# A change to a kernel

A Trainium2 kernel in raw Bass. Each change is traced through the code before it is run; then its result is given, and at the end why.

## The inputs

From the reference program:

~~~python
kernel_name = 'mk_conv_seq_d2_conv_nchw128_r2_482877'
~~~

The reference program's inputs, by name, type and shape:

~~~text
x: float32 [8, 64, 64, 64]
L0_conv_k_td: float32 [9, 64, 64]
L0_conv_k_dt: float32 [9, 64, 64]
L0_conv_k_lr: float32 [9, 64, 64]
L0_conv_k_rl: float32 [9, 64, 64]
L1_conv_gn1_w: float32 [64]
L1_conv_gn1_b: float32 [64]
L1_conv_w_qkv: float32 [384, 64]
L1_conv_w_out: float32 [64, 128]
L1_conv_gn2_w: float32 [64]
L1_conv_gn2_b: float32 [64]
~~~

## The kernel

This version passes the check below. Parts that the changes do not touch are left out, as marked.

~~~python
import numpy as np
import concourse.bass as bass
from concourse import mybir
from contextlib import ExitStack
F32 = mybir.dt.float32
F16 = mybir.dt.float16
ALU = mybir.AluOpType
ACT = mybir.ActivationFunctionType
B, C, H, W = 8, 64, 64, 64
KW = 9
P = 2 * C
J = W // 2
HALO = 2
TAPS = 2 * HALO + 1
ROW = B * J
STEPS = H - 1
GROUPS = 2
GB = B // GROUPS
SLOTS = 3
LOW_SCALE = 256.0
PROJ_SCALE = 2.0
BODY = 9
LONG_BODY = 21
RAW_ROWS = 7
RAW_SLOTS = 3
RAW_FIRST = 2
RAW_B = RAW_ROWS * W + 2
assert H == W and STEPS % BODY == 0 and LONG_BODY == RAW_ROWS * RAW_SLOTS and STEPS % LONG_BODY == 0
HEADS, DH = 4, 32
assert HEADS * DH == P
NW = W * J
CHUNK = 512
NCHUNK = NW // CHUNK
UNITS = 2 * NCHUNK
KBANKS = NW // 2 // P
EPS_GN, EPS_ATTN = 1e-5, 1e-6
SUBS = 4
SUB = CHUNK // SUBS
HALVES = slice(0, J // 2), slice(J // 2, J)
BLOCKS = STEPS // BODY
TAP_ORDER = (HALO, 0, 1, 3, 4)
def columns(d):
    off = d - HALO
    return slice(max(0, -off), J - max(0, off)), slice(max(0, off), J + min(0, off))
def constants():
    p = np.arange(P)
    head = p // DH
    group = (p % C) // 2
    row = np.arange(SUBS * DH)
    places = SUBS * head[:, None] + (row // DH)[None, :] == (row % DH)[None, :]
    return np.concatenate([np.eye(P), head[:, None] == head[None, :], (group[:, None] == group[None, :]) / 4.0,
                           places], axis=1).astype(np.float32)
def build(nc, x, k_td, k_dt, k_lr, k_rl, gn1_w, gn1_b, w_qkv, w_out, gn2_w, gn2_b, consts, out):
    with ExitStack() as ctx:
        def sb(name, shape, dt=F32):
            return ctx.enter_context(nc.sbuf_tensor(name, shape, dt))
        def sem(name):
            return ctx.enter_context(nc.semaphore(name))
        scan_rows = sb("scan_rows", [P, SLOTS * ROW + B * (W + 2)])
        state = scan_rows[:, 0:SLOTS * ROW].rearrange("p (s b j) -> p s b j", s=SLOTS, b=B)
        parts = sb("parts", [P, 4 * NW], F16)
        nw, nr = 4 * TAPS * P, SLOTS * B * J
        w_high, w_low = (parts[:, n * nw:(n + 1) * nw].rearrange("p (s t n) -> p s t n", s=4, t=TAPS) for n in range(2))
        high, low, high_down = (parts[:, 2 * nw + n * nr:2 * nw + (n + 1) * nr]
                                .rearrange("p (s b j) -> p s b j", s=SLOTS, b=B) for n in range(3))
        stacked = parts[:, :].rearrange("p (r d n) -> p r d n", r=2, d=2)
        rows_h = sb("rows_h", [P, H, B, J])
        cols_w = sb("cols_w", [P, W * B * J])
        bank = [ctx.enter_context(nc.psum_tensor(f"bank{n}", [P, 512], F32)) for n in range(8)]
        conv = ((bank[0], bank[4], bank[6]), (bank[1], bank[5], bank[7]))
        key_ps, tok_ps, acc_ps, query_ps, small_ps, out_ps = bank[0:2], bank[2], bank[3], bank[4:6], bank[6], bank[7]
        proj_ps = (out_ps, small_ps, out_ps, out_ps)
        conv_rows = [[c[:, 0:GB * J].rearrange("p (b j) -> p b j", b=GB) for c in conv[g]] for g in range(GROUPS)]
        cols = cols_w[:, :].rearrange("p (w b j) -> p w b j", w=W, b=B)
        raw = cols_w[:, 0:RAW_SLOTS * B * RAW_B].rearrange("p (s b e) -> p s b e", s=RAW_SLOTS, b=B)
        row0 = scan_rows[:, SLOTS * ROW:].rearrange("p (b w) -> p b w", b=B)
        flat_h = rows_h[:, :, :, :].rearrange("p h b j -> p (h b j)")
        qp = flat_h[:, 0:2 * UNITS * CHUNK].rearrange("p (r u n) -> p r u n", r=2, u=UNITS)
        recip_b = flat_h[:, 2 * UNITS * CHUNK:3 * UNITS * CHUNK].rearrange("p (u n) -> p u n", u=UNITS)
        proj = flat_h[:, 3 * UNITS * CHUNK:3 * UNITS * CHUNK + 2 * NW].rearrange("p (r n) -> p r n", r=2)
        yn = sb("yn", [P, 2, NW])
        wts = yn[:, :, :].rearrange("p r n -> p (r n)")[:, 0:4 * TAPS * P].rearrange("p (s t n) -> p s t n", s=4, t=TAPS)
        tok = sb("tok", [P, 2, 512])
        kp = sb("kp", [P, 4, 512])
        ex = sb("ex", [P, 4, 512])
        fin = sb("fin", [P, J, W])
        fin_last = flat_h[:, 2 * UNITS * CHUNK:2 * UNITS * CHUNK + J * W].rearrange("p (j w) -> p j w", j=J)
        cst = sb("cst", [P, 3 * P + SUBS * DH])
        ident, same_head, group_mean, head_of = (cst[:, 0:P], cst[:, P:2 * P], cst[:, 2 * P:3 * P],
                                                 cst[:, 3 * P:3 * P + SUBS * DH])
        ones = sb("ones", [P, DH])
        row_of_ones = sb("row_of_ones", [P, 512], F16)
        first_row = sb("first_row", [P, P], F16)
        minus_one = sb("minus_one", [P, 1])
        part = sb("part", [P, P])
        half = sb("half", [P, B])
        wl = sb("wl", [P, 3, 2, C])
        wol = sb("wol", [C, P])
        w_two = sb("w_two", [P, 2, P])
        w_two_high = sb("w_two_high", [P, 2, P], F16)
        w_two_low = sb("w_two_low", [P, 2, 2, P], F16)
        two_idents = sb("two_idents", [P, C], F16)
        w_v = sb("w_v", [P, P])
        w_o = sb("w_o", [P, C])
        norm = sb("norm", [P, 4])
        stats = tok[:, :, :].rearrange("p r n -> p (r n)")[:, 0:B * (2 * BLOCKS - 1) * 6]\
            .rearrange("p (b s k) -> p b s k", b=B, s=2 * BLOCKS - 1)
        agg = sb("agg", [P, B, 2])
# ... lines 109 to 125 left out
        zeroed = sem("zeroed")
        blanked, cleared = sem("blanked"), sem("cleared")
# ... lines 128 to 141 left out
        wt_done, wt_ready = sem("wt_done"), sem("wt_ready")
        stat_ready, stat_done = sem("stat_ready"), sem("stat_done")
        chain = sem("chain")
        high_part, low_part = sem("high_part"), sem("low_part")
        first_yn, first_high, first_low = sem("first_yn"), sem("first_high"), sem("first_low")
        yn_ready, tok_done, tok_ready = sem("yn_ready"), sem("tok_done"), sem("tok_ready")
        key_done, key_exp, kp_ready, acc_used = sem("key_done"), sem("key_exp"), sem("kp_ready"), sem("acc_used")
        query_done, query_exp, qp_ready = sem("query_done"), sem("query_exp"), sem("qp_ready")
# ... lines 150 to 157 left out
        affine_ready, affine_done, fin_ready = sem("affine_ready"), sem("affine_done"), sem("fin_ready")
        def at_least(eng, s, n):
            if not isinstance(n, int) or n > 0:
                eng.wait_ge(s, n)
        def settled(eng):
            eng.sem_inc(passed, 1)
        def load_weights(eng, s, k):
            for pi, po, tap, pair in ((0, 0, 0, 0), (1, 1, 0, 0), (1, 0, 1, 0), (0, 1, 1, 1)):
                n = TAPS - tap
                eng.dma_start(wts[pi * C:(pi + 1) * C, s, pair:pair + n, po * C:(po + 1) * C],
                              k[tap:KW:2, :, :].rearrange("t i o -> i t o")).then_inc(wts_loaded[s], 16)
        def split_weights(eng, k):
            eng.wait_ge(wts_loaded[k], 64)
            eng.wait_ge(blanked, 1)
            eng.tensor_copy(w_high[:, k], wts[:, k]).then_inc(w_high_ready[k], 1)
            eng.wait_ge(w_high_ready[k], 1)
            eng.tensor_tensor(wts[:, k], wts[:, k], w_high[:, k], ALU.subtract).then_inc(w_high_ready[k], 1)
            eng.wait_ge(w_high_ready[k], 2)
            eng.tensor_scalar(w_low[:, k], wts[:, k], LOW_SCALE, None, ALU.mult).then_inc(w_low_ready[k], 1)
        def small_step(b, n):
            if isinstance(b, int):
                return n + 1 if b == 1 else 6 * b - 8 + (n - 3 if b == B + 1 else n + 1)
            return b * 6 + (n - 7)
        def chunk_of(i):
            return slice(i * CHUNK, (i + 1) * CHUNK)
        def has_next(b, cur):
            return cur and not (isinstance(b, int) and b == B - 1)
        def low_of(eng, b, par, d, ready):
            at_least(eng, high_part, 2 * b + (d + 1))
            here, there = slice(d * C, (d + 1) * C), slice((1 - d) * C, (2 - d) * C)
            eng.tensor_tensor(stacked[there, par, d], yn[here, par], stacked[here, par, d], ALU.subtract)\
               .then_inc(ready, 1)
        def batches(eng, body):
            for b in (0, 1):
                body(b, b % 2, True, b >= 1, False)
            with eng.Fori(0, (B - 4) // 2) as n:
                for i in range(2):
                    body(n * 2 + (2 + i), i, True, True, True)
            for b in (B - 2, B - 1):
                body(b, b % 2, True, True, True)
            body(B, 0, False, True, True)
            body(B + 1, 1, False, False, True)
        def one_head(m, h):
            src = bounce[m, SUBS * h:SUBS * (h + 1), :]
            return bass.AP(tensor=src.tensor, offset=src.offset, ap=[[0, DH], [DH * SUB, UNITS // 2], [1, CHUNK]])
        bounce = nc.dram_tensor("bounce", (2, P, SUB), F32).ap()
        block = ctx.enter_context(nc.Block())
        @block.sync
        def _(sp):
            sp.dma_start(row0[0:C, :, 1:1 + W], x[:, :, 0, :].rearrange("b c w -> c b w")).then_inc(row0_loaded, 16)
            sp.dma_start(row0[C:P, :, 0:W], x[:, :, 0, :].rearrange("b c w -> c b w")).then_inc(row0_loaded, 16)
            def load_raw(n, first, last, loaded):
                s, h0 = n % RAW_SLOTS, 1 + n * RAW_ROWS
                for half in range(2):
                    at = 1 - half
                    sp.dma_start(raw[half * C:(half + 1) * C, s, :, at + first * W:at + last * W],
                                 x[:, :, h0 + first:h0 + last, :].rearrange("b c h w -> c b (h w)")).then_inc(loaded, 16)
            for n in range(STEPS // RAW_ROWS):
                s = n % RAW_SLOTS
# ... lines 217 to 234 left out
            def broadcast(c, m):
                at_least(sp, recip_ready, 2 * c + m + 1)
                settled(sp)
                at_least(sp, recip_sent[m], 64 * c)
                settled(sp)
                sp.dma_start(bounce[m], recip[:, m, :]).then_inc(bounced, 16)
                at_least(sp, bounced, 16 * (2 * c + m + 1))
                settled(sp)
                at_least(sp, normed, UNITS * c)
                for h in range(HEADS):
                    sp.dma_start(recip_b[h * DH:(h + 1) * DH, 4 * m:4 * m + 4, :], one_head(m, h))\
                      .then_inc(recip_sent[m], 16)
            def store(c, rows, fin=fin):
                for d in range(2):
                    dst = out[bass.ds(c, 1), :, :, :] if not isinstance(c, int) else out[c:c + 1]
                    dst = dst.rearrange("o c (j d) w -> d (o c) j w", d=2)[d]
                    sp.dma_start(dst[:, rows, :], fin[d * C:(d + 1) * C, rows, :]).then_inc(stored, 16)
# ... lines 252 to 268 left out
            for c in (B - 3, B - 2):
                sp.wait_ge(fin_ready, c + 2)
                store(c, slice(0, J))
            for h, rows in enumerate(HALVES):
                sp.wait_ge(fin_ready, B + 1 + h)
                store(B - 1, rows, fin_last)
            sp.wait_ge(stored, 1 + 32 * (B + 1))
        @block.gpsimd
        def _(pool):
            for count in (affine_ready, fin_ready, stored):
                pool.sem_inc(count, 1)
            nc.gpsimd.memset(ones[:], 1.0)
            nc.gpsimd.memset(row_of_ones[:], 1.0)
            nc.gpsimd.memset(first_row[:], 0.0).then_inc(cleared, 1)
            pool.wait_ge(cleared, 1)
            nc.gpsimd.memset(first_row[0:1, :], 1.0)
            nc.gpsimd.memset(minus_one[:], -1.0)
            nc.gpsimd.memset(part[:], 1.0 / DH)
            nc.gpsimd.memset(half[:], -0.5)
            nc.gpsimd.memset(w_two_low[:], 0.0).then_inc(zeroed, 1)
            for k in range(1, 4):
                split_weights(pool, k)
            pool.wait_ge(var_ready, 1)
            nc.gpsimd.tensor_tensor(scale1[:, :], dev[:, :], half[:, :], ALU.pow).then_inc(scale_ready, 1)
            pool.wait_ge(scale_ready, 1)
            nc.gpsimd.tensor_scalar(scale1[:, :], scale1[:, :], norm[:, 0:1], 1.0 / PROJ_SCALE, ALU.mult,
                                    ALU.mult).then_inc(scale_ready, 1)
            def normalise_units(b, par, m):
                at_least(pool, recip_sent[m], 64 * b)
                for u in range(4 * m, 4 * m + 4):
                    nc.gpsimd.tensor_tensor(qp[:, 1 - par, u, :], qp[:, 1 - par, u, :], recip_b[:, u, :],
                                            ALU.mult).then_inc(normed, 1)
            def iteration(b, par, cur, prev, pp):
                if cur and prev:
                    normalise_units(b, par, 0)
                if pp:
                    at_least(pool, small_read, small_step(b, 5))
                    nc.gpsimd.tensor_tensor(scale2[:, par:par + 1], dev2[:, 1:2], half[:, 0:1], ALU.pow)\
                        .then_inc(scale_ready, 1)
                    at_least(pool, scale_ready, 2 * b - 1)
                    settled(pool)
                    nc.gpsimd.tensor_scalar(scale2[:, par:par + 1], scale2[:, par:par + 1], norm[:, 2:3], None,
                                            ALU.mult).then_inc(scale_ready, 1)
                    at_least(pool, scale_ready, 2 * b)
                    settled(pool)
                    nc.gpsimd.tensor_scalar(shift2[:, par:par + 1], dev2[:, 3:4], scale2[:, par:par + 1],
                                            norm[:, 3:4], ALU.mult, ALU.add).then_inc(affine_ready, 1)
                if cur and prev:
                    normalise_units(b, par, 1)
                if pp and prev:
                    at_least(pool, affine_done, b - 1)
                    at_least(pool, stored, b * 32 - 63)
                    nc.gpsimd.tensor_tensor(
                        fin[:, :, :].rearrange("p j w -> p w j"),
                        proj[:, par, :].rearrange("p (w j) -> p w j", j=J),
                        cols[:, :, bass.ds(b - 2, 1), :].rearrange("p w o j -> p w (o j)"), ALU.add)\
                        .then_inc(fin_ready, 1)
            batches(pool, iteration)
        @block.tensor
        def _(pe):
            for k in range(4):
                rows = (1, 64, 128, 191)[k]
                pe.wait_ge(w_high_ready[k], 1)
                with pe.Fori(0, STEPS - BODY + 1, BODY) as s:
                    for u in range(BODY):
                        for g in range(GROUPS):
                            pe.wait_ge(high_ready[g], s + (rows + u))
                            for part_n, (rows_16, ready, w) in enumerate(
# ... lines 337 to 339 left out
                                if ready is not None:
                                    pe.wait_ge(ready[g], s + (rows + u))
                                for d in TAP_ORDER:
                                    to, of = columns(d)
                                    last = nc.tensor.matmul(conv_rows[g][u % SLOTS][:, :, to], w[:, k, d, :],
                                                            rows_16[:, u % SLOTS, g * GB:(g + 1) * GB, of],
                                                            start=part_n == 0 and d == HALO,
                                                            stop=part_n == 2 and d == TAP_ORDER[-1])
                            last.then_inc(conv_done[g], 1)
            pe.wait_ge(zeroed, 1)
            pe.wait_ge(consts_loaded, 16)
            pe.wait_ge(proj_loaded, 48)
            for n in range(3):
                nc.tensor.transpose(tok_ps[:, n * P:(n + 1) * P], wl[:, n].rearrange("p d c -> p (d c)"), ident)
            nc.tensor.transpose(acc_ps[:, 0:C], wol[:, :], cst[0:C, 0:C]).then_inc(wt_done, 1)
            for n, v in enumerate((agg[:, :, 0], spread[:, :])):
                pe.wait_ge(stat_ready, n + 1)
                nc.tensor.matmul(small_ps[:, n * B:(n + 1) * B], group_mean, v, start=True, stop=True)\
                    .then_inc(stat_done, 1)
            def token_major(b, par, i):
                first = isinstance(b, int) and b == 0
                if first and i == 0:
                    pe.wait_ge(wt_ready, 2)
                if first and i < NCHUNK - 1:
                    pe.wait_ge(first_low, 2 * i + 2)
                elif first or i == 0:
                    at_least(pe, low_part, 2 * (b + 1))
                at_least(pe, tok_ready, 4 * b + i)
                for n in range(4):
                    at = (4 * i + n) * P
                    for d in range(2):
                        t = nc.tensor.matmul(tok_ps[:, n * P + d * C:n * P + (d + 1) * C],
                                             stacked[:, par, d, at:at + P], two_idents[:, :], start=True, stop=True)
                t.then_inc(tok_done, 1)
            def keys(b, par, i):
                for m in (2 * i, 2 * i + 1):
                    at_least(pe, kp_ready, KBANKS * b + m - 1)
                    nc.tensor.matmul(key_ps[m % 2][:, :], first_row[:, :], row_of_ones[:, :], start=True, stop=False)
                    for n in range(2):
                        at = (2 * m + n) * P
                        for d in range(2):
                            for part_n, w in enumerate((w_two_high[:, 1], w_two_low[:, d, 1])):
                                k = nc.tensor.matmul(key_ps[m % 2][:, (2 * n + d) * P:(2 * n + d + 1) * P],
                                                     stacked[:, par, d, at:at + P], w,
                                                     start=False, stop=n == d == part_n == 1)
                    k.then_inc(key_done, 1)
            def queries(b, par, i):
                for d in range(2):
                    u = 2 * i + d
                    at_least(pe, qp_ready, UNITS * b + u - 1)
                    nc.tensor.matmul(query_ps[d][:, :], first_row[:, :], row_of_ones[:, :], start=True, stop=False)
                    for part_n, w in enumerate((w_two_high[:, 0], w_two_low[:, d, 0])):
                        q = nc.tensor.matmul(query_ps[d][:, :], w, stacked[:, par, d, i * CHUNK:(i + 1) * CHUNK],
                                             start=False, stop=part_n == 1)
                    q.then_inc(query_done, 1)
            def gather(b, i):
                at_least(pe, kp_ready, KBANKS * b + 2 * i + 2)
                at_least(pe, tok_ready, 4 * b + i + 1)
                if i == 0:
                    at_least(pe, acc_read, b)
                for n in range(4):
                    for d in range(2):
                        nc.tensor.matmul(acc_ps[d * C:(d + 1) * C, 0:P], tok[:, i % 2, n * P + d * C:n * P + (d + 1) * C],
                                         kp[:, (2 * i + n // 2) % 4, (n % 2) * 2 * P + d * P:(n % 2) * 2 * P + (d + 1) * P],
                                         start=i == 0 and n == 0, stop=i == 3 and n == 3, skip_group_check=True)
                for n in range(4):
                    last = nc.tensor.matmul(acc_ps[DH * n:DH * (n + 1), P:3 * P], ones[:, :],
                                            kp[:, (2 * i + n // 2) % 4, (n % 2) * 2 * P:(n % 2 + 1) * 2 * P],
                                            start=False, stop=i == 3, skip_group_check=True)
                last.then_inc(acc_used, 1)
            def small(b, n, prev):
                at_least(pe, small_read, small_step(b, n) - 1)
                if n == 0 or not prev and n == 4:
                    at_least(pe, proj_read, NCHUNK * (b - 2) + 2)
                if n == 0:
                    at_least(pe, acc_read, b)
                    for d in range(2):
                        nc.tensor.matmul(small_ps[:, 0:P], acc_s[:, d * P:(d + 1) * P], part[:, :],
                                         start=d == 0, stop=d == 1)
                    last = nc.tensor.matmul(small_ps[:, P:2 * P], w_v[:, :], acc_g[:, :], start=True, stop=True)
                if n == 2:
                    last = nc.tensor.matmul(small_ps[:, 0:C], kv[:, :], w_o[:, :], start=True, stop=True)
                if n >= 4:
                    at_least(pe, stat_ready, 2 * (b - 2) + n - 1)
                    last = nc.tensor.matmul(small_ps[:, 0:1], group_mean, agg2[:, 0:1] if n == 4 else dev2[:, 2:3],
                                            start=True, stop=True)
                last.then_inc(small_done, 1)
            def denominators(b, par, m):
                at_least(pe, small_read, small_step(b, 2 * m + 1) - 1)
                at_least(pe, qp_ready, UNITS * (b - 1) + 4 * m + 4)
                for s in range(SUBS):
                    for u in range(4):
                        last = nc.tensor.matmul(small_ps[DH * u:DH * (u + 1), 0:SUB], den_w[:, s * DH:(s + 1) * DH],
                                                qp[:, 1 - par, 4 * m + u, s * SUB:(s + 1) * SUB],
                                                start=s == 0, stop=s == SUBS - 1)
                last.then_inc(small_done, 1)
            def output(c, cpar, i):
                at_least(pe, proj_read, NCHUNK * c + (0, 0, 1, 3)[i])
                if isinstance(c, int) and c == B - 1:
                    pe.wait_ge(normed_last, 2 * i + 2)
                else:
                    at_least(pe, normed, UNITS * c + 2 * i + 2)
                for d in range(2):
                    last = nc.tensor.matmul(proj_ps[i][d * C:(d + 1) * C, :], mix[:, :],
                                            qp[:, cpar, 2 * i + d, :], start=True, stop=True)
                last.then_inc(proj_done, 1)
            def iteration(b, par, cur, prev, pp):
                for i in range(4):
                    if cur:
# ... lines 449 to 478 left out
        def _(dve):
            def row_low_part(slot, g, rows):
                gb = slice(g * GB, (g + 1) * GB)
                dve.wait_ge(row_ready[g], rows)
                nc.vector.tensor_tensor(low[:, slot, gb, :], state[:, slot, gb, :],
                                        high[:, slot, gb, :], ALU.subtract).then_inc(low_ready[g], 1)
            def start(g, rows, src):
                gb = slice(g * GB, (g + 1) * GB)
                nc.vector.tensor_copy(high[:, 0, gb, :], src).then_inc(high_ready[g], 1)
                nc.vector.tensor_copy(state[:, 0, gb, :], src).then_inc(row_ready[g], 1)
                row_low_part(0, g, rows)
            def step(u, g, rows, add, beside):
                slot = (u + 1) % SLOTS
                gb = slice(g * GB, (g + 1) * GB)
                for to, ready in ((high[:, slot, gb, :], high_ready), (state[:, slot, gb, :], row_ready)):
                    nc.vector.scalar_tensor_tensor(
                        out=to, in0=conv[g][u % SLOTS][:, 0:GB * J].rearrange("p (b j) -> p b j", b=GB), scalar=0.0, in1=add,
                        op0=ALU.max, op1=ALU.add).then_inc(ready[g], 1)
                beside(g)
                row_low_part(slot, g, rows)
# ... lines 499 to 541 left out
                        def stat(b, g):
                            first, count = ((0, BODY // 2), (BODY // 2, BODY - BODY // 2))[g]
                            nc.vector.bn_stats(stats[:, b, bass.ds(n * 2 + (g - 2), 1), :].rearrange("p o s -> p (o s)"),
                                               cols[:, bass.ds(n * -BODY + (W + first), count), b, :])
                        steps(n, stat)
            def link(ins, count):
                ins.then_inc(chain, 1)
                dve.wait_ge(chain, count)
# ... lines 550 to 552 left out
            for b in range(B):
                last = nc.vector.bn_stats(stats[:, b, 2 * BLOCKS - 2, :], cols[:, 0:W - (BLOCKS - 1) * BODY, b, :])
            link(last, 1)
            for b in range(B):
                last = nc.vector.bn_aggr(agg[:, b, :], stats[:, b, :, :].rearrange("p n s -> p (n s)"))
            last.then_inc(stat_ready, 1)
            dve.wait_ge(wt_ready, 1)
            for d in range(2):
                half_p = slice(d * C, (d + 1) * C)
                last = nc.vector.tensor_tensor(w_two_low[half_p, d], w_two[half_p], w_two_high[half_p], ALU.subtract)
            last.then_inc(wt_ready, 1)
            dve.wait_ge(stat_ready, 1)
            dve.wait_ge(stat_done, 1)
            mean1, var1 = small_ps[:, 0:B], small_ps[:, B:2 * B]
            link(nc.vector.scalar_tensor_tensor(out=dev[:, :], in0=mean1, scalar=-1.0, in1=agg[:, :, 0],
                                                op0=ALU.mult, op1=ALU.add), 2)
            link(nc.vector.tensor_tensor(dev[:, :], dev[:, :], dev[:, :], ALU.mult), 3)
# ... lines 570 to 576 left out
            def normalise(b, par):
                at_least(dve, query_done, UNITS * (b - 1))
                one = lambda v: v[:, bass.ds(b, 1)]
                nc.vector.tensor_scalar(yn[:, par, :].rearrange("p (w j) -> p w j", j=J),
                                        cols[:, :, bass.ds(b, 1), :].rearrange("p w o j -> p w (o j)"),
                                        one(scale1), one(shift1), ALU.mult, ALU.add).then_inc(yn_ready, 1)
            def keys(b, i):
                for m in (2 * i, 2 * i + 1):
                    at_least(dve, key_exp, KBANKS * b + m + 1)
                    at_least(dve, acc_used, 4 * b + m // 2 - 1)
                    nc.vector.scalar_tensor_tensor(out=kp[:, m % 4, :], in0=ex[:, m % 2, :], scalar=1.0,
                                                   in1=key_ps[m % 2][:, :], op0=ALU.min, op1=ALU.max)\
                        .then_inc(kp_ready, 1)
            def queries(b, par, i):
                for u in (2 * i, 2 * i + 1):
                    at_least(dve, query_exp, UNITS * b + u + 1)
                    at_least(dve, proj_done, NCHUNK * (b - 2) + i + 1)
                    nc.vector.scalar_tensor_tensor(out=qp[:, par, u, :], in0=ex[:, 2 + u % 2, :], scalar=1.0,
                                                   in1=query_ps[u % 2][:, :], op0=ALU.min, op1=ALU.max)\
                        .then_inc(qp_ready, 1)
            def small(b, n):
                at_least(dve, small_done, small_step(b, n))
                if n == 0:
                    nc.vector.tensor_tensor(den_w[:, :], small_ps[:, 0:P], head_of, ALU.mult)
                    nc.vector.tensor_tensor(kv[:, :], small_ps[:, P:2 * P], same_head, ALU.mult).then_inc(small_read, 1)
                if n == 2:
                    nc.vector.tensor_copy(mix[:, :], small_ps[:, 0:C]).then_inc(small_read, 1)
                if n == 4:
                    at_least(dve, affine_ready, b - 1)
                    mean2 = small_ps[:, 0:1]
                    nc.vector.tensor_scalar(dev2[:, 3:4], mean2, -1.0, None, ALU.mult)
                    nc.vector.scalar_tensor_tensor(out=dev2[:, 0:1], in0=mean2, scalar=-1.0, in1=agg2[:, 0:1],
                                                   op0=ALU.mult, op1=ALU.add).then_inc(small_read, 1)
                    at_least(dve, small_read, small_step(b, n))
                    nc.vector.tensor_scalar(dev2[:, 2:3], dev2[:, 0:1], dev2[:, 0:1], agg2[:, 1:2],
                                            ALU.mult, ALU.add).then_inc(stat_ready, 1)
                if n == 5:
                    nc.vector.tensor_scalar(dev2[:, 1:2], small_ps[:, 0:1], EPS_GN, None, ALU.add)\
                        .then_inc(small_read, 1)
                if n in (1, 3):
                    m = n // 2
                    at_least(dve, recip_ready, 2 * (b - 1) + m)
                    nc.vector.tensor_scalar(den[:, :], small_ps[:, 0:SUB], EPS_ATTN, None, ALU.add).then_inc(small_read, 1)
                    at_least(dve, small_read, small_step(b, n))
                    at_least(dve, bounced, 16 * (2 * (b - 2) + m + 1))
                    nc.vector.reciprocal(recip[:, m, :], den[:, :]).then_inc(recip_ready, 1)
            def output_stats(b, par, prev):
                for i in range(NCHUNK):
                    if i == 0 or not prev:
                        at_least(dve, proj_read, NCHUNK * (b - 1) if prev else NCHUNK * (b - 2) + i + 1)
                    last = nc.vector.bn_stats(stats2[:, i, :], proj[:, par, i * CHUNK:(i + 1) * CHUNK])
                last.then_inc(norm2, 1)
                at_least(dve, norm2, b - 1)
                settled(dve)
                nc.vector.bn_aggr(agg2[:, :], stats2[:, :, :].rearrange("p n s -> p (n s)")).then_inc(stat_ready, 1)
            def iteration(b, par, cur, prev, pp):
                for i in range(4):
                    if i == 3 and pp:
                        small(b, 4)
                    if cur:
                        keys(b, i)
                    if i < 2 and prev:
                        small(b, 2 * i)
                    if i == 3 and has_next(b, cur):
                        low_of(dve, b + 1, 1 - par, 1, low_part)
                    if i == 3 and pp:
                        small(b, 5)
                    if cur:
                        queries(b, par, i)
                    if i < 2 and prev:
                        small(b, 2 * i + 1)
                    if i == 1 and pp:
                        output_stats(b, par, prev)
                    if i == 0 and has_next(b, cur):
                        normalise(b + 1, 1 - par)
                    if i == 2 and has_next(b, cur):
                        low_of(dve, b + 1, 1 - par, 0, low_part)
                if prev and not cur:
                    last_normalised(b, par)
                if pp and not prev:
                    last_residual(b, par)
            def last_normalised(b, par):
                for u in range(UNITS):
                    if u % 4 == 0:
                        dve.wait_ge(recip_sent[u // 4], 64 * b)
                    nc.vector.tensor_tensor(qp[:, 1 - par, u, :], qp[:, 1 - par, u, :], recip_b[:, u, :],
                                            ALU.mult).then_inc(normed_last, 1)
            def last_residual(b, par):
                for h, rows in enumerate(HALVES):
                    dve.wait_ge(affine_done, b - 1 + h)
                    nc.vector.tensor_tensor(
                        fin_last[:, rows, :].rearrange("p j w -> p w j"),
                        proj[:, par, :].rearrange("p (w j) -> p w j", j=J)[:, :, rows],
                        cols[:, :, b - 2, rows], ALU.add).then_inc(fin_ready, 1)
            for i in range(NCHUNK):
                w = slice(i * CHUNK // J, (i + 1) * CHUNK // J)
                nc.vector.tensor_scalar(yn[:, 0, i * CHUNK:(i + 1) * CHUNK].rearrange("p (w j) -> p w j", j=J),
                                        cols[:, w, 0, :], scale1[:, 0:1], shift1[:, 0:1], ALU.mult, ALU.add)\
                    .then_inc(yn_ready if i == NCHUNK - 1 else first_yn, 1)
                for d in range(2):
                    here, there, n = slice(d * C, (d + 1) * C), slice((1 - d) * C, (2 - d) * C), chunk_of(i)
                    if i == NCHUNK - 1:
                        dve.wait_ge(high_part, d + 1)
                    else:
                        dve.wait_ge(first_high, 2 * i + d + 1)
                    nc.vector.tensor_tensor(stacked[there, 0, d, n], yn[here, 0, n], stacked[here, 0, d, n],
                                            ALU.subtract).then_inc(low_part if i == NCHUNK - 1 else first_low, 1)
            batches(dve, iteration)
        @block.scalar
        def _(act):
            load_weights(act, 0, k_td)
            def down(slot, n, between=lambda: None):
                for g in range(GROUPS):
                    gb = slice(g * GB, (g + 1) * GB)
                    act.wait_ge(high_ready[g], n)
                    act.activation(high_down[:, slot, gb, :], high[:, slot, gb, :], ACT.Copy,
                                   scale=1.0 / LOW_SCALE).then_inc(down_ready[g], 1)
                    if g == 0:
                        between()
                for g in range(GROUPS):
                    act.wait_ge(row_ready[g], n)
            def save(slot, to):
                act.activation(to, state[:, slot, :, :], ACT.Copy).then_inc(saved, 1)
            def scatter(pw, u, n=0):
                ph, jh = u % 2, n * -3 + (H // 2 - 1 - (u + 1) // 2)
                dst = cols_w[ph * C:(ph + 1) * C, :].rearrange("p (w two b j) -> p w two b j", two=2, b=B, j=J)
                dst = dst[:, :, pw, :, bass.ds(jh, 1)].rearrange("p w b o -> p (o b) w")
                s = act.activation(dst, state[pw * C:(pw + 1) * C, (u + 1) % SLOTS, :, :], ACT.Copy)
                if pw == 1:
                    s.then_inc(saved, 1)
# ... lines 707 to 722 left out
            for k, rows in ((2, 129), (3, 192)):
                with act.Fori(0, STEPS // BODY) as n:
                    for u in range(BODY):
                        down((u + 1) % SLOTS, n * BODY + (rows + u))
                        w = n * BODY + (u + 1) if k == 2 else n * -BODY + (W - 2 - u)
                        save((u + 1) % SLOTS, cols[:, bass.ds(w, 1), :, :].rearrange("p o b j -> p (o b) j"))
            act.wait_ge(wt_done, 1)
            act.activation(w_two[:, :, :].rearrange("p q n -> p (q n)"), tok_ps[:, 0:2 * P], ACT.Copy, scale=PROJ_SCALE)
            act.activation(w_two_high[:, :, :].rearrange("p q n -> p (q n)"), tok_ps[:, 0:2 * P], ACT.Copy,
                           scale=PROJ_SCALE)
            act.activation(w_v[:, :], tok_ps[:, 2 * P:3 * P], ACT.Copy, scale=PROJ_SCALE)
            for d in range(2):
                half_p = slice(d * C, (d + 1) * C)
                act.activation(two_idents[half_p, :], ident[half_p, half_p], ACT.Copy)
            act.activation(w_o[:, :], acc_ps[:, 0:C], ACT.Copy).then_inc(wt_ready, 1)
            def high_of(b, par, d):
                if d == 0:
                    at_least(act, yn_ready, b + 1)
                half_p = slice(d * C, (d + 1) * C)
                act.activation(stacked[half_p, par, d], yn[half_p, par], ACT.Copy).then_inc(high_part, 1)
            def tokens(b, i):
                at_least(act, tok_done, 4 * b + i + 1)
                at_least(act, acc_used, 4 * b + i - 1)
                act.activation(tok[:, i % 2, :], tok_ps[:, :], ACT.Copy).then_inc(tok_ready, 1)
            def gathered(b):
                at_least(act, acc_used, 4 * b)
                at_least(act, small_read, small_step(b, 0) - 1)
                act.activation(acc_g[:, :], acc_ps[:, 0:P], ACT.Copy)
                act.activation(acc_s[:, :], acc_ps[:, P:3 * P], ACT.Copy).then_inc(acc_read, 1)
            def collect(c, cpar, chunks):
                for i in chunks:
                    at_least(act, proj_done, NCHUNK * c + i + 1)
                    if i == 0:
                        at_least(act, fin_ready, c)
                    act.activation(proj[:, cpar, i * CHUNK:(i + 1) * CHUNK], proj_ps[i][:, :], ACT.Copy)\
                       .then_inc(proj_read, 1)
            def iteration(b, par, cur, prev, pp):
                for i in range(4):
                    if i == 0 and prev:
                        gathered(b)
                    if cur:
                        tokens(b, i)
                        for m in (2 * i, 2 * i + 1):
                            at_least(act, key_done, KBANKS * b + m + 1)
                            at_least(act, kp_ready, KBANKS * b + m - 1)
                            act.activation(ex[:, m % 2, :], key_ps[m % 2][:, :], ACT.Exp, bias=minus_one[:, :])\
                               .then_inc(key_exp, 1)
                    if i == 0 and pp:
                        collect(b - 2, par, (2,))
                    if cur:
                        for u in (2 * i, 2 * i + 1):
                            at_least(act, query_done, UNITS * b + u + 1)
                            at_least(act, qp_ready, UNITS * b + u - 1)
                            act.activation(ex[:, 2 + u % 2, :], query_ps[u % 2][:, :], ACT.Exp, bias=minus_one[:, :])\
                               .then_inc(query_exp, 1)
                    if i == 0 and pp:
                        collect(b - 2, par, (3,))
                    if i in (1, 2) and has_next(b, cur):
                        high_of(b + 1, 1 - par, i - 1)
                if cur and prev:
                    collect(b - 1, 1 - par, (0, 1))
                if pp:
                    at_least(act, affine_ready, b)
                    for rows in (slice(0, J),) if prev else HALVES:
                        part_o = proj[:, par, :].rearrange("p (w j) -> p w j", j=J)[:, :, rows]
                        act.activation(part_o, part_o, ACT.Identity, bias=shift2[:, par:par + 1],
                                       scale=scale2[:, par:par + 1]).then_inc(affine_done, 1)
                if prev and not cur:
                    collect(b - 1, 1 - par, (0, 1))
            for i in range(NCHUNK):
                act.wait_ge(*((yn_ready, 1) if i == NCHUNK - 1 else (first_yn, i + 1)))
                for d in range(2):
                    half_p = slice(d * C, (d + 1) * C)
                    act.activation(stacked[half_p, 0, d, chunk_of(i)], yn[half_p, 0, chunk_of(i)], ACT.Copy)\
                       .then_inc(high_part if i == NCHUNK - 1 else first_high, 1)
            batches(act, iteration)
_INS = ["x", "L0_conv_k_td", "L0_conv_k_dt", "L0_conv_k_lr", "L0_conv_k_rl", "L1_conv_gn1_w", "L1_conv_gn1_b",
        "L1_conv_w_qkv", "L1_conv_w_out", "L1_conv_gn2_w", "L1_conv_gn2_b"]
def kernel(**inputs):
    import concourse.bacc as bacc
    from concourse.bass_utils import run_bass_kernel_spmd
    nc = bacc.Bacc("TRN2", target_bir_lowering=False, num_devices=1)
    arrays = {name: np.ascontiguousarray(inputs[name]) for name in _INS}
    arrays["consts"] = constants()
    args = [nc.dram_tensor(name, a.shape, mybir.dt.from_np(a.dtype), kind="ExternalInput").ap()
            for name, a in arrays.items()]
    args.append(nc.dram_tensor("out", (B, C, H, W), F32, kind="ExternalOutput").ap())
    build(nc, *args)
    r = run_bass_kernel_spmd(nc, [arrays], core_ids=[0])
    return r.results[0]["out"]
~~~

## The check

Each version is built for the chip and then run in the instruction-level simulator with its race detector on. The run must end, and the outputs must be finite and agree with the reference within bounds. A version can fail by a data race, a semaphore race, a deadlock, NaN or inf, wrong values, a read of memory that it has not written, or a refusal by the build. The simulator fills memory that was never written with NaN and refuses most reads of bytes that still belong to an earlier tile.

## Change 1, to the kernel above

~~~diff
--- before.py
+++ after.py
@@ -63,7 +63,7 @@
         w_high, w_low = (parts[:, n * nw:(n + 1) * nw].rearrange("p (s t n) -> p s t n", s=4, t=TAPS) for n in range(2))
         high, low, high_down = (parts[:, 2 * nw + n * nr:2 * nw + (n + 1) * nr]
                                 .rearrange("p (s b j) -> p s b j", s=SLOTS, b=B) for n in range(3))
-        stacked = parts[:, :].rearrange("p (r d n) -> p r d n", r=2, d=2)
+        split = parts[:, :].rearrange("p (r k n) -> p r k n", r=2, k=2)
         rows_h = sb("rows_h", [P, H, B, J])
         cols_w = sb("cols_w", [P, W * B * J])
         bank = [ctx.enter_context(nc.psum_tensor(f"bank{n}", [P, 512], F32)) for n in range(8)]
@@ -71,6 +71,7 @@
         key_ps, tok_ps, acc_ps, query_ps, small_ps, out_ps = bank[0:2], bank[2], bank[3], bank[4:6], bank[6], bank[7]
         proj_ps = (out_ps, small_ps, out_ps, out_ps)
         conv_rows = [[c[:, 0:GB * J].rearrange("p (b j) -> p b j", b=GB) for c in conv[g]] for g in range(GROUPS)]
+        rows_of = slice(0, C), slice(C, P)
         cols = cols_w[:, :].rearrange("p (w b j) -> p w b j", w=W, b=B)
         raw = cols_w[:, 0:RAW_SLOTS * B * RAW_B].rearrange("p (s b e) -> p s b e", s=RAW_SLOTS, b=B)
         row0 = scan_rows[:, SLOTS * ROW:].rearrange("p (b w) -> p b w", b=B)
@@ -90,7 +91,7 @@
                                                  cst[:, 3 * P:3 * P + SUBS * DH])
         ones = sb("ones", [P, DH])
         row_of_ones = sb("row_of_ones", [P, 512], F16)
-        first_row = sb("first_row", [P, P], F16)
+        first_rows = sb("first_rows", [P, P], F16)
         minus_one = sb("minus_one", [P, 1])
         part = sb("part", [P, P])
         half = sb("half", [P, B])
@@ -98,8 +99,8 @@
         wol = sb("wol", [C, P])
         w_two = sb("w_two", [P, 2, P])
         w_two_high = sb("w_two_high", [P, 2, P], F16)
-        w_two_low = sb("w_two_low", [P, 2, 2, P], F16)
-        two_idents = sb("two_idents", [P, C], F16)
+        w_two_low = sb("w_two_low", [P, 2, P], F16)
+        ident_16 = sb("ident_16", [P, P], F16)
         w_v = sb("w_v", [P, P])
         w_o = sb("w_o", [P, C])
         norm = sb("norm", [P, 4])
@@ -182,11 +183,9 @@
             return slice(i * CHUNK, (i + 1) * CHUNK)
         def has_next(b, cur):
             return cur and not (isinstance(b, int) and b == B - 1)
-        def low_of(eng, b, par, d, ready):
-            at_least(eng, high_part, 2 * b + (d + 1))
-            here, there = slice(d * C, (d + 1) * C), slice((1 - d) * C, (2 - d) * C)
-            eng.tensor_tensor(stacked[there, par, d], yn[here, par], stacked[here, par, d], ALU.subtract)\
-               .then_inc(ready, 1)
+        def low_of(eng, b, par):
+            at_least(eng, high_part, b + 1)
+            eng.tensor_tensor(split[:, par, 1], yn[:, par], split[:, par, 0], ALU.subtract).then_inc(low_part, 1)
         def batches(eng, body):
             for b in (0, 1):
                 body(b, b % 2, True, b >= 1, False)
@@ -279,13 +278,14 @@
                 pool.sem_inc(count, 1)
             nc.gpsimd.memset(ones[:], 1.0)
             nc.gpsimd.memset(row_of_ones[:], 1.0)
-            nc.gpsimd.memset(first_row[:], 0.0).then_inc(cleared, 1)
+            nc.gpsimd.memset(first_rows[:], 0.0).then_inc(cleared, 1)
             pool.wait_ge(cleared, 1)
-            nc.gpsimd.memset(first_row[0:1, :], 1.0)
+            for d in range(2):
+                nc.gpsimd.memset(first_rows[d * C:d * C + 1, :], 1.0).then_inc(cleared, 1)
+            pool.wait_ge(cleared, 3)
             nc.gpsimd.memset(minus_one[:], -1.0)
             nc.gpsimd.memset(part[:], 1.0 / DH)
-            nc.gpsimd.memset(half[:], -0.5)
-            nc.gpsimd.memset(w_two_low[:], 0.0).then_inc(zeroed, 1)
+            nc.gpsimd.memset(half[:], -0.5).then_inc(zeroed, 1)
             for k in range(1, 4):
                 split_weights(pool, k)
             pool.wait_ge(var_ready, 1)
@@ -361,37 +361,41 @@
                 if first and i == 0:
                     pe.wait_ge(wt_ready, 2)
                 if first and i < NCHUNK - 1:
-                    pe.wait_ge(first_low, 2 * i + 2)
+                    pe.wait_ge(first_low, i + 1)
                 elif first or i == 0:
-                    at_least(pe, low_part, 2 * (b + 1))
+                    at_least(pe, low_part, b + 1)
                 at_least(pe, tok_ready, 4 * b + i)
                 for n in range(4):
                     at = (4 * i + n) * P
-                    for d in range(2):
-                        t = nc.tensor.matmul(tok_ps[:, n * P + d * C:n * P + (d + 1) * C],
-                                             stacked[:, par, d, at:at + P], two_idents[:, :], start=True, stop=True)
+                    for k in range(2):
+                        t = nc.tensor.matmul(tok_ps[:, n * P:(n + 1) * P], split[:, par, k, at:at + P],
+                                             ident_16[:, :], start=n == k == 0, stop=k == 1, skip_group_check=True)
                 t.then_inc(tok_done, 1)
             def keys(b, par, i):
-                for m in (2 * i, 2 * i + 1):
-                    at_least(pe, kp_ready, KBANKS * b + m - 1)
-                    nc.tensor.matmul(key_ps[m % 2][:, :], first_row[:, :], row_of_ones[:, :], start=True, stop=False)
-                    for n in range(2):
-                        at = (2 * m + n) * P
+                at_least(pe, kp_ready, KBANKS * b + 2 * i)
+                for d in range(2):
+                    nc.tensor.matmul(key_ps[d][:, :], first_rows[rows_of[d], :], row_of_ones[rows_of[d], :],
+                                     start=True, stop=False)
+                for n in range(4):
+                    at = (4 * i + n) * P
+                    for k, w in ((0, w_two_high), (0, w_two_low), (1, w_two_high)):
                         for d in range(2):
-                            for part_n, w in enumerate((w_two_high[:, 1], w_two_low[:, d, 1])):
-                                k = nc.tensor.matmul(key_ps[m % 2][:, (2 * n + d) * P:(2 * n + d + 1) * P],
-                                                     stacked[:, par, d, at:at + P], w,
-                                                     start=False, stop=n == d == part_n == 1)
-                    k.then_inc(key_done, 1)
+                            last = nc.tensor.matmul(key_ps[d][:, n * P:(n + 1) * P], split[rows_of[d], par, k, at:at + P],
+                                                    w[rows_of[d], 1], start=False, stop=n == 3 and k == 1)
+                            if n == 3 and k == 1:
+                                last.then_inc(key_done, 1)
             def queries(b, par, i):
+                at_least(pe, qp_ready, UNITS * b + 2 * i)
                 for d in range(2):
-                    u = 2 * i + d
-                    at_least(pe, qp_ready, UNITS * b + u - 1)
-                    nc.tensor.matmul(query_ps[d][:, :], first_row[:, :], row_of_ones[:, :], start=True, stop=False)
-                    for part_n, w in enumerate((w_two_high[:, 0], w_two_low[:, d, 0])):
-                        q = nc.tensor.matmul(query_ps[d][:, :], w, stacked[:, par, d, i * CHUNK:(i + 1) * CHUNK],
-                                             start=False, stop=part_n == 1)
-                    q.then_inc(query_done, 1)
+                    nc.tensor.matmul(query_ps[d][:, :], first_rows[rows_of[d], :], row_of_ones[rows_of[d], :],
+                                     start=True, stop=False)
+                for k, w in ((0, w_two_high), (0, w_two_low), (1, w_two_high)):
+                    for d in range(2):
+                        last = nc.tensor.matmul(query_ps[d][:, :], w[rows_of[d], 0],
+                                                split[rows_of[d], par, k, i * CHUNK:(i + 1) * CHUNK],
+                                                start=False, stop=k == 1)
+                        if k == 1:
+                            last.then_inc(query_done, 1)
             def gather(b, i):
                 at_least(pe, kp_ready, KBANKS * b + 2 * i + 2)
                 at_least(pe, tok_ready, 4 * b + i + 1)
@@ -400,7 +404,7 @@
                 for n in range(4):
                     for d in range(2):
                         nc.tensor.matmul(acc_ps[d * C:(d + 1) * C, 0:P], tok[:, i % 2, n * P + d * C:n * P + (d + 1) * C],
-                                         kp[:, (2 * i + n // 2) % 4, (n % 2) * 2 * P + d * P:(n % 2) * 2 * P + (d + 1) * P],
+                                         kp[:, (2 * i + d) % 4, n * P:(n + 1) * P],
                                          start=i == 0 and n == 0, stop=i == 3 and n == 3, skip_group_check=True)
                 for n in range(4):
                     last = nc.tensor.matmul(acc_ps[DH * n:DH * (n + 1), P:3 * P], ones[:, :],
@@ -557,10 +561,8 @@
                 last = nc.vector.bn_aggr(agg[:, b, :], stats[:, b, :, :].rearrange("p n s -> p (n s)"))
             last.then_inc(stat_ready, 1)
             dve.wait_ge(wt_ready, 1)
-            for d in range(2):
-                half_p = slice(d * C, (d + 1) * C)
-                last = nc.vector.tensor_tensor(w_two_low[half_p, d], w_two[half_p], w_two_high[half_p], ALU.subtract)
-            last.then_inc(wt_ready, 1)
+            nc.vector.tensor_tensor(w_two_low[:, :, :], w_two[:, :, :], w_two_high[:, :, :], ALU.subtract)\
+                .then_inc(wt_ready, 1)
             dve.wait_ge(stat_ready, 1)
             dve.wait_ge(stat_done, 1)
             mean1, var1 = small_ps[:, 0:B], small_ps[:, B:2 * B]
@@ -637,8 +639,6 @@
                         keys(b, i)
                     if i < 2 and prev:
                         small(b, 2 * i)
-                    if i == 3 and has_next(b, cur):
-                        low_of(dve, b + 1, 1 - par, 1, low_part)
                     if i == 3 and pp:
                         small(b, 5)
                     if cur:
@@ -650,7 +650,7 @@
                     if i == 0 and has_next(b, cur):
                         normalise(b + 1, 1 - par)
                     if i == 2 and has_next(b, cur):
-                        low_of(dve, b + 1, 1 - par, 0, low_part)
+                        low_of(dve, b + 1, 1 - par)
                 if prev and not cur:
                     last_normalised(b, par)
                 if pp and not prev:
@@ -673,14 +673,13 @@
                 nc.vector.tensor_scalar(yn[:, 0, i * CHUNK:(i + 1) * CHUNK].rearrange("p (w j) -> p w j", j=J),
                                         cols[:, w, 0, :], scale1[:, 0:1], shift1[:, 0:1], ALU.mult, ALU.add)\
                     .then_inc(yn_ready if i == NCHUNK - 1 else first_yn, 1)
-                for d in range(2):
-                    here, there, n = slice(d * C, (d + 1) * C), slice((1 - d) * C, (2 - d) * C), chunk_of(i)
-                    if i == NCHUNK - 1:
-                        dve.wait_ge(high_part, d + 1)
-                    else:
-                        dve.wait_ge(first_high, 2 * i + d + 1)
-                    nc.vector.tensor_tensor(stacked[there, 0, d, n], yn[here, 0, n], stacked[here, 0, d, n],
-                                            ALU.subtract).then_inc(low_part if i == NCHUNK - 1 else first_low, 1)
+                n = chunk_of(i)
+                if i == NCHUNK - 1:
+                    dve.wait_ge(high_part, 1)
+                else:
+                    dve.wait_ge(first_high, i + 1)
+                nc.vector.tensor_tensor(split[:, 0, 1, n], yn[:, 0, n], split[:, 0, 0, n],
+                                        ALU.subtract).then_inc(low_part if i == NCHUNK - 1 else first_low, 1)
             batches(dve, iteration)
         @block.scalar
         def _(act):
@@ -731,15 +730,11 @@
             act.activation(w_two_high[:, :, :].rearrange("p q n -> p (q n)"), tok_ps[:, 0:2 * P], ACT.Copy,
                            scale=PROJ_SCALE)
             act.activation(w_v[:, :], tok_ps[:, 2 * P:3 * P], ACT.Copy, scale=PROJ_SCALE)
-            for d in range(2):
-                half_p = slice(d * C, (d + 1) * C)
-                act.activation(two_idents[half_p, :], ident[half_p, half_p], ACT.Copy)
+            act.activation(ident_16[:, :], ident, ACT.Copy)
             act.activation(w_o[:, :], acc_ps[:, 0:C], ACT.Copy).then_inc(wt_ready, 1)
-            def high_of(b, par, d):
-                if d == 0:
-                    at_least(act, yn_ready, b + 1)
-                half_p = slice(d * C, (d + 1) * C)
-                act.activation(stacked[half_p, par, d], yn[half_p, par], ACT.Copy).then_inc(high_part, 1)
+            def high_of(b, par):
+                at_least(act, yn_ready, b + 1)
+                act.activation(split[:, par, 0], yn[:, par], ACT.Copy).then_inc(high_part, 1)
             def tokens(b, i):
                 at_least(act, tok_done, 4 * b + i + 1)
                 at_least(act, acc_used, 4 * b + i - 1)
@@ -777,8 +772,8 @@
                                .then_inc(query_exp, 1)
                     if i == 0 and pp:
                         collect(b - 2, par, (3,))
-                    if i in (1, 2) and has_next(b, cur):
-                        high_of(b + 1, 1 - par, i - 1)
+                    if i == 1 and has_next(b, cur):
+                        high_of(b + 1, 1 - par)
                 if cur and prev:
                     collect(b - 1, 1 - par, (0, 1))
                 if pp:
@@ -791,10 +786,8 @@
                     collect(b - 1, 1 - par, (0, 1))
             for i in range(NCHUNK):
                 act.wait_ge(*((yn_ready, 1) if i == NCHUNK - 1 else (first_yn, i + 1)))
-                for d in range(2):
-                    half_p = slice(d * C, (d + 1) * C)
-                    act.activation(stacked[half_p, 0, d, chunk_of(i)], yn[half_p, 0, chunk_of(i)], ACT.Copy)\
-                       .then_inc(high_part if i == NCHUNK - 1 else first_high, 1)
+                act.activation(split[:, 0, 0, chunk_of(i)], yn[:, 0, chunk_of(i)], ACT.Copy)\
+                   .then_inc(high_part if i == NCHUNK - 1 else first_high, 1)
             batches(act, iteration)
 _INS = ["x", "L0_conv_k_td", "L0_conv_k_dt", "L0_conv_k_lr", "L0_conv_k_rl", "L1_conv_gn1_w", "L1_conv_gn1_b",
         "L1_conv_w_qkv", "L1_conv_w_out", "L1_conv_gn2_w", "L1_conv_gn2_b"]
~~~

### Trace

1. Hunks in order.
- `stacked` (p r d n) becomes `split` (p r k n) over the same `parts` bytes; `rows_of` is added.
- `first_row` becomes `first_rows`; `w_two_low` shrinks to [P,2,P]; `two_idents` becomes `ident_16` [P,P].
- `low_of` becomes one full-height subtract, with `high_part` and `low_part` at one count per batch.
- Pool: two one-row memsets on `cleared`; the `w_two_low` memset is gone; `zeroed` moves to `half`.
- PE: `token_major` (bank 2), `keys` (banks 0, 1), `queries` (banks 4, 5), `gather` (`kp` indexing, bank 3).
- DVE: one `w_two_low` subtract; one `low_of` call at i == 2; the first-batch loop uses single counts.
- ACT: `ident_16` copy, single `high_of` at i == 1, first-batch loop.

2. Views and space. `parts` holds 4*2048 fp16 per partition and `split` has 2*2*2048 elements, so the shape fits. `w_two_low` falls from 1024 to 512 bytes and the identity grows from 128 to 256, so SBUF use shrinks.

3. Pool start. `cleared` reaches 1 with the zero memset, then `pool.wait_ge(cleared, 1)`. Rows 0 and 64 are set, giving 3, and the pool waits for 3. Does PE see them? The `half` memset that raises `zeroed` is issued after that wait, and PE has `pe.wait_ge(zeroed, 1)`. `half` is read by the pool's `pow` after `var_ready`, which follows PE's `stat_done`, itself after `zeroed`. The removed memset of `w_two_low` leaves no half unwritten: the DVE subtract covers all of [P,2,P].

4. Weights. ACT writes `w_two`, `w_two_high`, `w_v`, `ident_16`, then `w_o` with `wt_ready` 1; its queue is FIFO. DVE waits 1, subtracts and raises it to 2. PE waits `wt_ready` 2 before the first token matmul, so `ident_16` and `w_two_low` are written by then. `cst` is loaded, because ACT is behind `wt_done`, which PE gives after `consts_loaded`. Both subtract inputs start at partition 0.

5. Does the algebra match? Before, half d of `stacked[:, par, d]` held high and the other half held low, both multiplied by `w_two_high`. That works only if both 64-row halves of the weight are the same matrix, which the old use requires. Old sum: wh*(high+low) + wl*high. The new triples `(0, w_two_high), (0, w_two_low), (1, w_two_high)` on rows d give wh*high + wl*high + wh*low, the same terms. The constant is 1, since only row d*C of each half of `first_rows` is one. `row_of_ones` is one on all partitions.

6. Tokens. `split[:, par, k, at:at+P]` transposed by `ident_16` puts partition d*C+c in column n*P+d*C+c, the old place. Flags: start only for n=0, k=0. That clears bank 2's bits over all four quadrants, because M=128. For n=1, k=0 has start False on columns 128..255, whose bits are clear, so it overwrites; k=1 adds. n=3 behaves alike on 384..511. The PSUM page of the Trainium skill gives this idiom for groups on disjoint columns. Stop at k=1 with a later start=False is covered by `skip_group_check=True`, and stop has no effect on the bits. The next call clears again after `tok_ready` 4b+i.

7. Keys, i=0, b=0: the wait is on 0, hence skipped. Banks 0 and 1 were last used by the convolution, which had to finish before the statistics and `first_low`. Each opener writes all 512 columns with start=True, and the rest accumulate. `key_done` rises at n=3, k=1, first for d=0 (bank 0), then d=1. ACT wants 8b+m+1 and reads bank m%2: m=0 sees 1 with bank 0 finished. PE may still write bank 1 then, another bank. i=1 waits `kp_ready` 2, i=3 waits 6: DVE has consumed both banks, and each DVE read follows ACT's read through `key_exp`. b=4, i=2: 36, likewise.

8. Is there a row-tile collision? K=64 operands at partition 64 form row tile 64 and at partition 0 row tile 0. The two tiles always write different banks: `key_ps[0]` against `key_ps[1]`, `query_ps[0]` against `query_ps[1]`. Stationary and moving operands share start partitions in every call. A full-height matmul writes none of these four banks in this phase. The error needs one bank for two row tiles, and that does not arise. The tensor engine page states that matmuls complete in program order, so counts from mixed tiles stay ordered.

9. Queries: wait `qp_ready` 8b+2i. Before, u=2i waited 8b+2i-1 and u=2i+1 waited 8b+2i, so the strictest value is unchanged and only meets the first bank earlier. Could that make a cycle? Entry 2i-1 depends on `query_done` 8b+2i, raised by the preceding call, so no. The same reasoning holds for keys. Counts per batch stay 8 and 8.

10. Gather. Slot (2i+d)%4 now holds half d, token blocks 4i+0..3 in columns n*P. `kp[:, (2i+d)%4, n*P:...]` meets `tok` block n, half d. The ones-matmul is unchanged in text but its meaning moved: rows DH*n for n=0,1 get d=0, for n=2,3 d=1, and the column halves are different token blocks. Is the denominator wrong? `small` n=0 contracts all 128 rows with `part` 1/DH and adds both column halves, so the total over every token and half is unaltered. `acc_s` is otherwise not read in the printed lines. Slots 2i and 2i+1 are the same two as before, so the `acc_used` waits still protect them.

11. Batch counts. First batch: `first_yn`, `first_high`, `first_low` are 1, 2, 3 for chunks 0..2; chunk 3 gives `yn_ready` 1, `high_part` 1, `low_part` 1. PE waits `first_low` i+1, then `low_part` 1. Batch 1: `high_of(1)` waits `yn_ready` 2 and gives `high_part` 2; `low_of` waits 2 and gives `low_part` 2, which `token_major(1, ., 0)` wants. Batch 7 wants 8 and gets 8. `has_next` stops at b=7 on both engines.

12. Overwrites. `high_of(b+1)` writes `split[:, 1-par, 0]` last read by batch b-1. It waits for `normalise(b+1)`, which waits `query_done` 8b, all of batch b-1's queries; earlier PE matmuls are complete by order. `low_of(b+1)` is later still on DVE. `yn[:, 1-par]` was read by `high_of(b-1)` before `low_of(b-1)`, which precedes the new normalise on DVE. PE's order of calls within iteration is left out; the diff leaves it as it was.

13. Cycle through the moved halves? DVE at i=2 waits for ACT's i=1 work, which needs products up to i=1 that DVE has already released. ACT's `high_of` at i=1 needs `normalise` from DVE's i=0. Nothing waits backwards.

14. Weighing. No fault was found. The riskiest new access is the pair of interleaved 64-row accumulations in banks 0/1 and 4/5, closed by `key_ps[d]` and `query_ps[d]` paired with `rows_of[d]`, and by the wait `kp_ready, KBANKS * b + 2 * i`. Next is the single start in `tok_ps`, closed by `start=n == k == 0`. A leftover old name in the omitted lines remains a small risk. The forecast is that it passes.

Verdict before the run: it passes the check (chance of passing: 88 in 100).

### Result

The version passed the check. It also gave the right result on a Trainium2 chip.

## Why change 1 passed

A near version failed with a data race:

~~~text
RaceCondition: Serialization hazard (Pool instruction with Q7 core 0 writing SBUF partitions 64-79 then Pool instruction with Q7 core 4 writing SBUF partitions 64-79): the earlier instruction is Pool instruction #9 and engine Pool is only synchronized with Pool instructions through #7 when the current instruction issues; two Q7 cores both reading, or both writing, the same 16 SBUF partitions at the same time can corrupt data and hang the Pool engine (seen on trn2 hardware). Make the Pool engine wait for the earlier instruction's completion before it issues the current one.
Earlier instruction:
[cut]
~~~

From that version to this one:

~~~diff
--- before.py
+++ after.py
@@ -282,5 +282,6 @@
             pool.wait_ge(cleared, 1)
             for d in range(2):
-                nc.gpsimd.memset(first_rows[d * C:d * C + 1, :], 1.0)
+                nc.gpsimd.memset(first_rows[d * C:d * C + 1, :], 1.0).then_inc(cleared, 1)
+            pool.wait_ge(cleared, 3)
             nc.gpsimd.memset(minus_one[:], -1.0)
             nc.gpsimd.memset(part[:], 1.0 / DH)
~~~

The easiest place to break was the pool's start-up. `first_rows[d * C:d * C + 1, :]` is one row at partition 0, then one at partition 64. The message has core 0 writing partitions 64-79, which fits Q7 cores counted from the operand's start partition: for a memset starting at 64, core 0 writes partitions 64-79. In a full-height memset core 4 writes them. The near version lacked `.then_inc(cleared, 1)` and `pool.wait_ge(cleared, 3)`. Its one-row memset at 64 was followed by `memset(minus_one[:], -1.0)` over all partitions, so core 0 and core 4 could write 64-79 together. The message does not name the tensors; this pair is likely. Pool was "only synchronized with Pool instructions through #7", which fits `pool.wait_ge(cleared, 1)` after the zero memset. The wait for 3 (one zero memset plus two row memsets) holds `minus_one` back until both rows are complete. The old `first_row[0:1, :]` started at 0, where core 0 owns the same partitions in both instructions, so it needed no such wait.

On PE, `key_ps[d]` and `query_ps[d]` keep the two 64-row tiles in different banks, and `start=n == k == 0` clears the token bank once per call.

The trace in hindsight. The forecast was right. Steps 6 to 9 close the PE risks: one clear per token bank, and a bank per row tile. Step 3 recounts `cleared` to 3 correctly but asks only whether PE sees the rows. It never asks what the wait does between pool instructions on partitions 64-79, and step 14 does not rank it. That is an omission. Step 12 says DVE's `yn` overwrite follows reads "before `low_of(b-1)`", which the waits on `high_part` support. Step 8's "A full-height matmul writes none of these four banks in this phase" holds: tokens use bank 2, gather bank 3, small work and projection banks 6 and 7. Step 12 rests partly on PE's left-out `iteration`, as it says. The result settles the doubt about leftover old names.

To carry over. When a change adds a Pool compute instruction starting at a partition other than 0, list its Pool neighbours touching the same 16 partitions, count cores from each operand's start, and require a completion wait or an explicit drain between them where different cores both read, or both write, those partitions.
